# A change to a kernel

A Trainium2 kernel in raw Bass for eight cores. Each change is traced through the code before it is run; then its result is given, and at the end why.

## The inputs

From the reference program:

~~~python
kernel_name = 'mk_seq_postln_d2_jaxref_r8_3ec474'
~~~

The reference program's inputs, by name, type and shape, before any split over the cores:

~~~text
L0_attn_x: float32 [2, 1024, 128]
L0_attn_Wq: float32 [128, 128]
L0_attn_Wk: float32 [128, 128]
L0_attn_Wv: float32 [128, 128]
L0_attn_Wo: float32 [128, 128]
L0_attn_bo: float32 [128]
L0_ffn_q_w: float32 [128, 128]
L0_ffn_q_b: float32 [128]
L0_ffn_k_w: float32 [128, 64]
L0_ffn_k_b: float32 [64]
L0_ffn_v_w: float32 [128, 64]
L0_ffn_v_b: float32 [64]
L0_ffn_o_w: float32 [128, 128]
L0_ffn_o_b: float32 [128]
L0_ffn_router_w: float32 [128, 8]
L0_ffn_router_b: float32 [8]
L0_ffn_w1: float32 [8, 128, 256]
L0_ffn_b1: float32 [8, 256]
L0_ffn_w2: float32 [8, 256, 128]
L0_ffn_b2: float32 [8, 128]
L1_attn_Wq: float32 [16, 128, 64]
L1_attn_Wk: float32 [16, 128, 64]
L1_attn_Wv: float32 [16, 128, 64]
L1_attn_proj_w: float32 [128, 1024]
L1_attn_proj_b: float32 [128]
L1_ffn_gate_w: float32 [14, 128]
L1_ffn_w1: float32 [14, 128, 256]
L1_ffn_b1: float32 [14, 256]
L1_ffn_w2: float32 [14, 256, 128]
L1_ffn_b2: float32 [14, 128]
~~~

## The kernel

This version passes the check below. Parts that the changes do not touch are left out, as marked.

~~~python
from contextlib import ExitStack, contextmanager
import concourse.bass as bass
from concourse import mybir
F32 = mybir.dt.float32
F32R = mybir.dt.float32r
BF16 = mybir.dt.bfloat16
ALU = mybir.AluOpType
ACT = mybir.ActivationFunctionType
AX = mybir.AxisListType
P = 128
D = 128
B, S = 2, 1024
CORES = 8
SHARE = CORES // B
OWN = S // SHARE
OC = OWN // P
H = 16
BANK = 512
CB = BANK // P
CH = S // P
NB = S // BANK
G = 4
HG = H // G
HD = D // H
MROW = 0
# ... lines 26 to 29 left out
HS = 64
# ... lines 31 to 34 left out
class Phase:
    def __init__(self, nc, tag):
        self.nc, self.tag, self.buffers, self.semaphores = nc, tag, ExitStack(), []
    def sb(self, name, shape, dt=F32):
        return self.buffers.enter_context(self.nc.sbuf_tensor(f"{self.tag}_{name}", shape, dt))
    def sem(self, name):
        self.semaphores.append(self.nc.alloc_semaphore(name=f"{self.tag}_{name}"))
        return self.semaphores[-1]
    @contextmanager
    def block(self):
# ... lines 45 to 49 left out
class Banks:
    def __init__(self, ph, tensors):
        self.full = [ph.sem(f"bank{i}_full") for i in range(len(tensors))]
        self.free = [ph.sem(f"bank{i}_free") for i in range(len(tensors))]
        self.tensors = tensors
    def place(self, n):
        return n % len(self.tensors), n // len(self.tensors)
    def claim(self, pe, place):
        b, i = place
        if i:
            pe.wait_ge(self.free[b], i)
        return self.tensors[b]
    def filled(self, eng, place):
        b, i = place
        eng.wait_ge(self.full[b], i + 1)
        return self.tensors[b]
    def read(self, eng, place):
        b, i = place
        eng.wait_ge(self.free[b], i + 1)
class Kept:
    def __init__(self, nc, stack):
        def sb(name, shape, dt=F32):
            return stack.enter_context(nc.sbuf_tensor(name, shape, dt))
# ... lines 73 to 79 left out
        self.ident = sb("ident_sb", [P, P])
        self.identr = sb("identr", [P, P], F32R)
# ... lines 82 to 84 left out
        self.s_out = nc.alloc_semaphore(name="output_stored")
        self.s_ex1 = nc.alloc_semaphore(name="second_experts_loaded")
# ... lines 87 to 89 left out
    def keep_warm(self, pe, times, cols=BANK, bank=7):
        for _ in range(times):
# ... lines 92 to 94 left out
class HeadBuffers:
    def __init__(self, nc, stack, later):
        def sb(name, shape, dt=F32):
            return stack.enter_context(nc.sbuf_tensor(name, shape, dt))
        self.X = later.w1[:, 0:CB, :].rearrange("p e (c d) -> p (e c) d", d=D)
        self.XT = later.w1[:, CB:, :].rearrange("p e f -> p (e f)")
        self.qp = sb("qp", [P, G, S], F32R)
        self.hw = [sb(f"hw{i}", [P, 4, P]) for i in range(2)]
        self.hb = [sb(f"hb{i}", [P, 2]) for i in range(2)]
        self.vb = [sb(f"vb{i}", [P, D]) for i in range(2)]
        self.bo = sb("bo", [P, D])
        self.ob = sb("ob", [P, 1])
# ... lines 107 to 123 stand in the diff
    def place(self, ph):
        self.mf = ph.sb("mask", [P, P])
        self.s_id, self.s_w, self.s_m, self.s_pick, self.s_zero, self.s_clear, self.s_small = (ph.sem(x) for x in (
# ... lines 127 to 132 stand in the diff
        sp.dma_start(hb.X[:, 0:CB, :], xv[:, 0:CB, :]).then_inc(self.s_x[0], 16)
        sp.dma_start(K.ident[:], t["ident"]).then_inc(self.s_id, 16)
        sp.dma_start(hb.X[:, CB:, :], xv[:, CB:, :]).then_inc(self.s_x[1], 16)
# ... lines 136 to 150 stand in the diff
        pool.wait_ge(self.s_id, 16)
        pool.tensor_copy(K.identb[:], K.ident[:])
# ... lines 153 to 164 stand in the diff
    def tensor(self, pe):
        K, hb = self.K, self.hb
        pe.wait_ge(self.s_clear, 1)
        K.keep_warm(pe, 7, BANK - P)
        pe.wait_ge(self.s_id, 16)
        for n in range(NB):
            pe.wait_ge(self.s_x[n], 16)
            for c in range(CB):
                last = pe.transpose(K.bank(6 + n)[:, P * c:P * c + P], hb.X[:, CB * n + c, :], K.ident[:])
            last.then_inc(self.s_t, 1)
        pe.wait_ge(self.s_w, 48)
def project_phase(nc, K, hb, tag, layer, queries, load=None):
    ph = Phase(nc, tag)
    banks = Banks(ph, [K.bank(i) for i in range(6)])
    s_hi = ph.sem("hi_made")
    nq = queries.shape[1]
    width = min(BANK, nq)
    units = [(0, BANK * n, BANK) for n in range(NB)] + [(1, a, width) for a in range(0, nq, width)] + \
            [(2, BANK * n, BANK) for n in range(NB)]
    if load:
        load.place(ph)
        units.sort(key=lambda u: u[1])
# ... lines 187 to 195 stand in the diff
                load.tensor(pe)
            for n, (kind, a, cols) in enumerate(units):
                w = banks.claim(pe, banks.place(n))
                if load:
                    pe.wait_ge(load.s_xt, a // BANK + 1)
                if kind < 2:
                    last = pe.matmul(w[:, 0:cols], weights[:, kind, :], (queries if kind else hb.XT)[:, a:a + cols],
                                     start=True, stop=True)
                else:
                    for c in range(CB):
                        last = pe.matmul(w[:, P * c:P * c + P], hb.XT[:, a + P * c:a + P * c + P],
                                         weights[:, kind, :], start=True, stop=True)
                last.then_inc(banks.full[n % 6], 1)
        @block.scalar
        def _(act):
            if load:
                act.wait_ge(load.s_clear, 1)
                act.activation(K.table[:, 0:1], K.maskq[:, 0:1], ACT.Identity)
                act.wait_ge(load.s_w, 48)
            for n, (kind, a, cols) in enumerate(units):
                if kind < 2:
                    w = banks.filled(act, banks.place(n))
                    act.activation(hb.hi[kind][:, a:a + cols], w[:, 0:cols], ACT.Identity,
                                   bias=bias[:, kind:kind + 1]).then_inc(s_hi, 1)
        @block.vector
        def _(dve):
            if load:
                load.vector(dve)
                dve.wait_ge(load.s_w, 48)
                dve.wait_ge(load.s_zero, 1)
            for n, (kind, a, cols) in enumerate(units):
                w = banks.filled(dve, banks.place(n))
                if kind < 2:
                    dve.wait_ge(s_hi, rounded[n])
                    last = dve.scalar_tensor_tensor(hb.lo[kind][:, a:a + cols], w[:, 0:cols], bias[:, kind:kind + 1],
                                                    hb.hi[kind][:, a:a + cols].bitcast(F32), ALU.add, ALU.subtract)
                else:
                    c = a // P
                    last = dve.tensor_tensor(
                        hb.v[:, c:c + CB].rearrange("p c g (j r) -> p c (g j) r", r=32)[:, :, :, 0:HD],
                        w.rearrange("p (c h r) -> p c h r", c=CB, r=HD),
                        vb[:].rearrange("p (h r) -> p h r", r=HD).unsqueeze(1).broadcast_to([P, CB, H, HD]), ALU.add)
                last.then_inc(banks.free[n % 6], 1)
class Job:
    def __init__(self, g, q0, qw, causal):
        self.g, self.q0, self.qw, self.causal = g, q0, qw, causal
        self.chunks = range((q0 + qw) // P if causal else CH)
        self.halves = range(2 if self.chunks[-1] >= CB else 1)
# ... lines 244 to 251 left out
    def at(self, c, i):
        w = self.width(c)
        return slice(i * w, i * w + w)
    def ends_diagonal(self, i):
        c, j, heads = self.tiles[i]
        return self.causal and P * c >= self.q0 and j + heads == HG
    def keys(self, c, x):
        return min(BANK, self.q0 + P * c + P - BANK * x) if self.causal else BANK
# ... lines 260 to 266 stand in the diff
        total = sum((HG + HG) * job.width(c) for c in job.chunks)
        for c in job.chunks:
            for i, (chunk, _, heads) in enumerate(job.tiles):
                if chunk == c:
                    timed.append((n + done / total, ("score", n, i)))
                    done += heads * job.width(c)
            lagging.append(("weigh", n, c))
            if len(lagging) > LAG:
                timed.append((n + done / total, lagging.pop(0)))
                done += HG * job.width(c)
                if n and c == LAG - 1:
                    timed.append((n + done / total, ("out", n - 1, 0)))
    timed += [(last + 1.1, weigh) for weigh in lagging] + [(last + 1.5, ("out", last, 0))]
    for n, job in enumerate(jobs):
# ... lines 281 to 306 stand in the diff
    inv = [ph.sb(f"inv{i}", [P, widest]) for i in range(2)]
    ct = [ph.sb(f"ct{i}", [P, widest]) for i in range(2)]
    dn = ph.sb("dn", [P, 2, 16])
    rd = ph.sb("rd", [P, 16])
    inverses = [ph.sb(f"inverses{i}", [P, CB * HG]) for i in range(2)]
    rh = ph.sb("rh", [P, 2, 16], F32R)
    banks = Banks(ph, [K.bank(i) for i in range(WORK)])
    tiles = [K.bank(WORK + i) for i in range(TILES)]
    o_ps = K.bank(WORK + TILES)
    s_step = ph.sem("vector_step")
    s_mx = ph.sem("half_maxima")
    s_st, s_p, s_pv, s_oe = (ph.sem(x) for x in ("scores", "exp_done", "weighed", "outputs_read"))
    s_dn, s_rd, s_rr, s_ct = (ph.sem(x) for x in (
        "denominators_spread", "reciprocals", "reciprocals_back", "context"))
    s_ctc = [ph.sem(f"context_packed{i}") for i in range(2)]
    s_ahead = ph.sem("ahead")
    steps, last = attention_steps(jobs, late), len(jobs) - 1
# ... lines 324 to 332 stand in the diff
    chunk_tiles = {}
    for (n, i), at in tile_no.items():
        chunk_tiles[n, jobs[n].tiles[i][0]] = at + 1
# ... lines 336 to 350 stand in the diff
                    sp.dma_start(dn[:, n % 2, 0:qw // 32],
                                 oe[n % OUTPUTS][ONE::32, 0:qw].rearrange("j (a f) -> j a f", a=32)).then_inc(s_dn, 16)
                if kind == "reciprocal":
                    qw = jobs[n].qw
                    sp.wait_ge(s_rd, n + 1)
                    if n:
                        banks.read(sp, work["inverse", n - 1, 0])
                    for part in range(2):
                        sp.dma_start(rr[ONE + part::32, 0:qw].bitcast(F32).rearrange("j (a f) -> j a f", a=32),
                                     rh[:, part, 0:qw // 32].bitcast(F32)).then_inc(s_rr, 16)
                if kind == "out" and n == 0:
                    for dst, src in ahead:
                        sp.dma_start(dst, src).then_inc(s_ahead, 16)
                if kind == "inverse":
                    job = jobs[n]
                    sp.wait_ge(s_ct, n + 1)
                    for j in range(HG):
                        sp.dma_start(hb.ctc[HD * (HG * job.g + j):HD * (HG * job.g + j + 1), job.q0:job.q0 + job.qw],
                                     ct[n % 2][32 * j:32 * j + HD, 0:job.qw]).then_inc(s_ctc[n % 2], 16)
            for i in range(2):
                sp.wait_ge(s_ctc[i], 16 * HG * len(jobs[i:last - late + 1:2]))
            if ahead:
                sp.wait_ge(s_ahead, 16 * len(ahead))
        @block.gpsimd
# ... lines 375 to 382 stand in the diff
                    c = jobs[n].tiles[i][0]
                    x = pr[chunk_no[n, c] % RING][:, :, jobs[n].first(c):jobs[n].first(c) + P]
                    pool.wait_ge(s_p, chunk_tiles[n, c])
                    pool.affine_select(x, x, [[0, HG], [1, P]], ALU.is_ge, zero, base=0,
                                       channel_multiplier=-1).then_inc(s_sel, 1)
                if kind == "inverse":
                    job = jobs[n]
                    banks.read(pool, work[s])
                    if n >= 2:
                        pool.wait_ge(s_ctc[n % 2], 16 * HG * (n // 2))
                    pool.tensor_tensor(ct[n % 2][:, 0:job.qw], oe[n % OUTPUTS][:, 0:job.qw], inv[n % 2][:, 0:job.qw],
                                       ALU.mult).then_inc(s_ct, 1)
        @block.scalar
        def _(act):
# ... lines 397 to 418 stand in the diff
                if kind == "score":
                    job = jobs[n]
                    c, j, heads = job.tiles[i]
                    at, a, w = tile_no[n, i], job.first(c), job.width(c)
                    act.wait_ge(s_st, at + 1)
                    if chunk_no[n, c] >= RING:
                        act.wait_ge(s_pv, chunk_no[n, c] - RING + 1)
                    act.activation(pr[chunk_no[n, c] % RING][:, j:j + heads, a:a + w],
                                   tiles[at % TILES][:, 0:heads * w].rearrange("p (j q) -> p j q", q=w),
                                   ACT.Exp, scale=scale).then_inc(s_p, 1)
                if kind == "out":
                    act.wait_ge(s_pv, chunk_no[n, jobs[n].chunks[-1]] + 1)
                    if n >= OUTPUTS:
                        act.wait_ge(s_ct, n - OUTPUTS + 1)
                    act.activation(oe[n % OUTPUTS][:, 0:jobs[n].qw], o_ps[:, 0:jobs[n].qw], ACT.Copy).then_inc(s_oe, 1)
                if kind == "pack":
                    job, w = jobs[n], banks.filled(act, work[s])
                    r = slice(32 * job.g, 32 * job.g + 32)
                    act.activation(hb.ctc[r, job.q0:job.q0 + job.qw], w[r, 0:job.qw], ACT.Copy)\
                       .then_inc(banks.free[work[s][0]], 1)
                if kind == "inverse":
                    w = banks.filled(act, work[s])
                    if n >= 2:
                        act.wait_ge(s_ct, n - 1)
                    act.activation(inv[n % 2][:, 0:jobs[n].qw], w[:, 0:jobs[n].qw], ACT.Copy)\
                       .then_inc(banks.free[work[s][0]], 1)
        @block.vector
# ... lines 446 to 458 stand in the diff
                if kind == "spread":
                    w, qw = banks.filled(dve, work[s]), jobs[n].qw
                    if n - 2 > last - late:
                        banks.filled(dve, work["pack", n - 2, 0])
                    elif n >= 2:
                        dve.wait_ge(s_ctc[n % 2], 16 * HG * (n // 2))
                    dve.tensor_tensor(ct[n % 2][:, 0:qw], oe[n % OUTPUTS][:, 0:qw], w[:, 0:qw], ALU.mult)\
                       .then_inc(banks.free[work[s][0]], 1)
                if kind == "max":
                    job = jobs[n]
                    c, x, j, heads = job.maxima[i]
                    w, keys = banks.filled(dve, work[s]), job.keys(c, x)
                    mz = hb.mz[:, n % 2]
                    if n >= 2 and i == 0:
                        banks.filled(dve, work["top", n - 2, 0])
                    dst = mx[:, n % 2, c, x, j:j + heads] if len(job.halves) == 2 else \
# ... lines 475 to 483 left out
                    last_read.then_inc(banks.free[work[s][0]], 1)
                    if len(job.halves) == 2 and i == len(job.maxima) - 1:
                        for unit in range(max(0, i - WORK + 1), i + 1):
                            banks.read(dve, work["max", n, unit])
                        dve.tensor_tensor(mz[:, 0:job.qw // P, MROW::32], mx[:, n % 2, 0:job.qw // P, 0, :],
                                          mx[:, n % 2, 0:job.qw // P, 1, :], ALU.min).then_inc(s_mx, 1)
# ... lines 490 to 497 left out
                    dve.wait_ge(s_step, 2 * n + 2)
                    dve.tensor_tensor(rh[:, 1, 0:f], rd[:, 0:f], rh[:, 0, 0:f].bitcast(F32), ALU.subtract)\
                       .then_inc(s_rd, 1)
        @block.tensor
        def _(pe):
# ... lines 503 to 529 stand in the diff
                    c, x, j, heads = job.maxima[i]
                    w, keys = banks.claim(pe, work[s]), job.keys(c, x)
# ... lines 532 to 540 stand in the diff
                                         kpad[:, job.g, j + h, BANK * x:BANK * x + keys], start=True, stop=True)
                    last.then_inc(banks.full[work[s][0]], 1)
                if kind == "score":
                    job = jobs[n]
                    c, j, heads = job.tiles[i]
                    at, a, w = tile_no[n, i], job.first(c), job.width(c)
                    if i == 0:
                        banks.read(pe, work["top", n, 0])
                    if at >= TILES:
                        pe.wait_ge(s_p, at - TILES + 1)
# ... lines 551 to 554 left out
                if kind == "weigh":
                    job, c = jobs[n], i
                    a = job.first(c)
                    if (n, c) in selected:
                        pe.wait_ge(s_sel, selected[n, c] + 1)
# ... lines 560 to 568 left out
                if kind == "sums":
                    w = banks.claim(pe, work[s])
                    pe.wait_ge(s_oe, n + 1)
                    for c in range(jobs[n].qw // P):
                        last_pass = pe.matmul(w[:, HG * c:HG * c + HG], oe[n % OUTPUTS][:, P * c:P * c + P], hb.sums[:],
                                              start=True, stop=True)
                    last_pass.then_inc(banks.full[work[s][0]], 1)
                if kind == "spread":
                    w = banks.claim(pe, work[s])
                    banks.read(pe, work["sums", n, 0])
                    for c in range(jobs[n].qw // P):
                        for j in range(HG):
                            each = inverses[n % 2][:, HG * c + j:HG * c + j + 1].broadcast_to([P, 32])
                            last_pass = pe.matmul(w[32 * j:32 * j + 32, P * c:P * c + P], each, K.ident[:],
                                                  start=True, stop=True)
                    last_pass.then_inc(banks.full[work[s][0]], 1)
                if kind == "pack":
                    w, g, qw = banks.claim(pe, work[s]), jobs[n].g, jobs[n].qw
                    banks.read(pe, work["spread", n, 0])
                    pe.matmul(w[32 * g:32 * g + 32, 0:qw], hb.pack[:], ct[n % 2][:, 0:qw], start=True,
                              stop=True).then_inc(banks.full[work[s][0]], 1)
                if kind == "inverse":
                    w = banks.claim(pe, work[s])
                    pe.wait_ge(s_rr, 32 * (n + 1))
                    pe.matmul(w[:, 0:jobs[n].qw], hb.sel[:], rr[:, 0:jobs[n].qw], start=True,
                              stop=True).then_inc(banks.full[work[s][0]], 1)
WARM = 14
def norm_phase(nc, K, tag, X, XT, add, hb=None, out=None, split=False, router=None):
    ph = Phase(nc, tag)
# ... lines 598 to 600 left out
    cols = P * cb
    bias = hb.bo[:] if add == "context" else K.pb[:]
# ... lines 603 to 609 left out
    banks = Banks(ph, [K.bank(0), K.bank(1)])
# ... lines 611 to 615 left out
    with ph.block() as block:
        @block.sync
        def _(sp):
            if out is not None:
                ov = out.rearrange("(c p) d -> p c d", p=P)
                for n in range(nb):
                    sp.wait_ge(s_x, n + 1)
                    sp.dma_start(ov[:, cb * n:cb * n + cb, :], X[:, cb * n:cb * n + cb, :]).then_inc(K.s_out, 16)
                sp.wait_ge(K.s_out, 16 * nb)
        @block.gpsimd
        def _(pool):
            for n in range(nb):
                xs = X[:, cb * n:cb * n + cb, :]
                other = xs if add == "moe" else K.acc[:] if add == "clip" else bias.unsqueeze(1).broadcast_to([P, cb, D])
                pool.tensor_tensor(z[:, n], xs, other, ALU.add).then_inc(s_z, 1)
        @block.scalar
        def _(act):
# ... lines 633 to 645 left out
            for n in range(nb):
# ... lines 647 to 649 left out
                for c in range(cb):
                    last = act.activation(X[:, cb * n + c, :], z[:, n, c, :], ACT.Identity,
                                          bias=shift[:, n % 2, c:c + 1], scale=rs[:, n % 2, c:c + 1])
# ... lines 653 to 660 left out
        def _(dve):
            steps = [0]
# ... lines 663 to 709 left out
        def _(pe):
# ... lines 711 to 739 left out
def route_phase(nc, K, hb, tag, rw):
    ph = Phase(nc, tag)
# ... lines 742 to 744 left out
    with ph.block() as block:
        @block.tensor
        def _(pe):
            pe.matmul(w, hb.hw[1][:, 3, :], hb.ctc[:, 0:OWN], start=True, stop=True).then_inc(s_y, 1)
            pe.wait_ge(s_mt, 1)
            for c in range(OC):
                pe.matmul(K.bank(6)[:, P * c:P * c + rw.shape[1]], mt[:, P * c:P * c + P], rw[:], start=True, stop=True)
        @block.scalar
        def _(act):
            act.wait_ge(s_y, 1)
            act.activation(mt[:], w, ACT.Identity, bias=hb.ob[:]).then_inc(s_mt, 1)
            act.activation(K.xh[:], w, ACT.Identity, bias=hb.ob[:]).then_inc(s_xh, 1)
        @block.vector
        def _(dve):
            dve.wait_ge(s_mt, 1)
            dve.wait_ge(s_xh, 1)
            dve.tensor_tensor(K.xl[:], mt[:], K.xh[:].bitcast(F32), ALU.subtract)
class Experts:
    def __init__(self, nc, stack, tag, experts):
        def sb(name, shape, dt=F32):
            return stack.enter_context(nc.sbuf_tensor(f"{tag}_{name}", shape, dt))
# ... lines 766 to 778 left out
def experts_phase(nc, K, ex, tag, weights, floor, plus, ahead=(), later=(), split=False):
    ph = Phase(nc, tag)
# ... lines 781 to 796 left out
    s_ahead = ph.sem("ahead")
# ... lines 798 to 800 left out
    with ph.block() as block:
        @block.sync
        def _(sp):
            for dst, src in ahead:
                sp.dma_start(dst, src).then_inc(s_ahead, 16)
            for dst, src in later:
                sp.dma_start(dst, src).then_inc(K.s_ex1, 16)
            if ahead:
                sp.wait_ge(s_ahead, 16 * len(ahead))
        @block.gpsimd
        def _(pool):
            pool.memset(comb[:], 0.0).then_inc(s_comb, 1)
            for e in range(0 if split else E):
                pool.wait_ge(s_wh, e + 1)
                pool.tensor_tensor(ex.w1l[:, e, :], ex.w1[:, e, :], ex.w1h[:, e, :].bitcast(F32),
                                   ALU.subtract).then_inc(s_ws, 1)
        @block.scalar
        def _(act):
            for e in range(0 if split else E):
                act.activation(ex.w1h[:, e, :], ex.w1[:, e, :], ACT.Copy).then_inc(s_wh, 1)
            K.load_table(act, ACT.Exp)
            act.wait_ge(s_e, 1)
            act.activation(pb[:], lg[:], ACT.Exp).then_inc(s_s, 1)
            K.load_table(act, ACT.Gelu, 1)
            for e in range(E):
                w = up_banks.filled(act, up_banks.place(e))
                if e >= 2:
                    act.wait_ge(s_dn, e - 1)
                for f in range(FC):
                    last = act.activation(hid[e % 2][:, f, :], w[:, OWN * f:OWN * f + OWN], ACT.Gelu,
                                          bias=ex.b1[:, e, f:f + 1])
                    if f < FC - 1:
                        last.then_inc(s_g, 1)
                last.then_inc(up_banks.free[e % 3], 1)
                if e == 1:
                    act.wait_ge(s_ct, 1)
                    act.activation(combt[:], K.bank(7)[:, 0:OWN].rearrange("p (c t) -> p c t", c=OC),
                                   ACT.Copy).then_inc(s_ctr, 1)
# ... lines 839 to 915 left out
class RowWeights:
    def __init__(self, nc, stack):
        def sb(name, shape):
            return stack.enter_context(nc.sbuf_tensor(name, shape, F32))
# ... lines 920 to 930 left out
def row_steps():
    timed, lagging = [], []
# ... lines 933 to 956 left out
def rows_phase(nc, K, rw, tag, scale, spare, ex, loaded):
    ph = Phase(nc, tag)
# ... lines 959 to 964 left out
    ones = ph.sb("ones", [P, HS])
    mx = ph.sb("mx", [P, 2, CB, 2])
    mz = ph.sb("mz", [P, 2, CH, P], F32R)
    ri = ph.sb("ri", [P, BANK])
    on = [ph.sb(f"on{n}", [P, BANK]) for n in range(NP)]
    vd = [nc.dram_tensor(f"{tag}_values{i}", [P * H, HS], F32).ap() for i in range(OC)]
    banks = Banks(ph, [K.bank(i) for i in range(ROW_WORK)])
# ... lines 972 to 974 left out
    s_rnd, s_qd, s_kb = ph.sem("rounded"), ph.sem("queries_hi_twice"), ph.sem("keys_hi_twice")
    s_vd, s_v, s_mx = ph.sem("values_in_dram"), ph.sem("values_in_rows"), ph.sem("half_maxima")
    s_sel, s_wh = ph.sem("masked"), ph.sem("w1_rounded")
    s_st, s_p, s_pv, s_add, s_on = (ph.sem(x) for x in ("scores", "exp_done", "weighed", "added", "normalized"))
    steps = row_steps()
    work = {s: banks.place(n) for n, s in enumerate(s for s in steps if s[0] in ROW_WORK_STEPS)}
    TILES, UNITS = len(ROW_TILES), len(ROW_MAXIMA)
# ... lines 982 to 984 left out
    with ph.block() as block:
        @block.sync
        def _(sp):
            for kind, n, i in steps:
                if kind == "project" and i == 1:
                    sp.wait_ge(s_rnd, 8 * n + 4)
                    sp.dma_start(qa[n][HS:P, :].bitcast(F32), qa[n][0:HS, :].bitcast(F32)).then_inc(s_qd, 16)
                if kind == "project" and i == 3:
                    sp.wait_ge(s_rnd, 8 * n + 8)
                    sp.dma_start(kb[n][0:HS, :].bitcast(F32), ka[n][0:HS, :].bitcast(F32)).then_inc(s_kb, 16)
                if kind == "project" and i == 5:
                    for h in range(2):
                        banks.read(sp, work["project", n, 4 + h])
                    sp.dma_start(vd[n].rearrange("(x i) k -> x (i k)", i=H), vs[:]).then_inc(s_vd, 16)
                    sp.wait_ge(s_vd, 16 * (n + 1))
                    sp.dma_start(v[n], vd[n].rearrange("(c p) k -> p c k", p=P)).then_inc(s_v, 16)
        @block.gpsimd
        def _(pool):
            pool.memset(mz[:].bitcast(F32), 0.0).then_inc(s_const, 1)
            pool.memset(ones[:], 1.0).then_inc(s_const, 1)
            pool.wait_ge(s_const, 2)
            for i in range(OC):
                pool.memset(kb[i][HS:HS + 1, :].bitcast(F32), 1.0).then_inc(s_one, 1)
            pool.wait_ge(s_one, OC)
            zero, e = pool.to_reg(0.0), 0
            for n in range(NP):
                for c in range(CH):
                    x = (pr[c] if c else ps[n % 2])[:, 0:P]
                    pool.wait_ge(s_p, TILES * n + chunk_tiles[c])
                    pool.affine_select(x, x, [[1, P]], ALU.is_ge, zero, base=0, channel_multiplier=-1).then_inc(s_sel, 1)
                    if n and c < CH - 2 and e < ex.n:
                        if e == 0:
                            pool.wait_ge(K.s_ex1, loaded)
                        pool.tensor_copy(ex.w1h[:, e, :], ex.w1[:, e, :]).then_inc(s_wh, 1)
                        pool.wait_ge(s_wh, e + 1)
                        pool.tensor_tensor(ex.w1l[:, e, :], ex.w1[:, e, :], ex.w1h[:, e, :].bitcast(F32), ALU.subtract)
                        e += 1
        @block.scalar
        def _(act):
            K.load_table(act, ACT.Exp)
            for s in steps:
# ... lines 1026 to 1043 left out
                if kind == "score":
                    c, x = ROW_TILES[i]
                    a, b = row_tile(c, x)
                    at = TILES * n + i
# ... lines 1048 to 1053 left out
                    dst = pr[c][:, a - P * c:b - P * c] if c else ps[n % 2][:, a:b]
                    act.activation(dst, tiles[at % ROW_SCORES][:, 0:b - a], ACT.Exp, scale=scale).then_inc(s_p, 1)
        @block.vector
        def _(dve):
            dve.wait_ge(s_const, 2)
            for s in steps:
                kind, n, i = s
                if kind == "project" and ROW_PROJECTIONS[i][0] != "v":
                    what, h = ROW_PROJECTIONS[i]
                    w = banks.filled(dve, work[s])
                    hi, lo, rows = (ka, ka, slice(HS, P)) if what == "k" else (qa, qb, slice(0, HS))
# ... lines 1065 to 1070 left out
                if kind == "max":
# ... lines 1072 to 1075 left out
                    w, cols = banks.filled(dve, work[s]), min(BANK, P * (c + 1) - BANK * x)
                    dst = mx[:, n % 2, c - CB, x:x + 1] if c >= CB else mz[:, n % 2, c, HS:HS + 1]
# ... lines 1078 to 1109 left out
        def _(pe):
            for s in steps:
# ... lines 1112 to 1123 left out
                if kind == "max":
                    c, x = ROW_MAXIMA[i]
                    w, cols = banks.claim(pe, work[s]), min(BANK, P * (c + 1) - BANK * x)
# ... lines 1127 to 1145 left out
                if kind == "score":
                    c, x = ROW_TILES[i]
                    a, b = row_tile(c, x)
                    at, pair, s0 = TILES * n + i, n // 2, S * (n % 2)
# ... lines 1150 to 1153 left out
                    if at >= ROW_SCORES:
                        pe.wait_ge(s_p, at - ROW_SCORES + 1)
# ... lines 1156 to 1160 left out
                if kind == "weigh":
                    pe.wait_ge(s_sel, CH * n + i + 1)
# ... lines 1163 to 1172 left out
                if kind == "denominators":
# ... lines 1174 to 1181 left out
                    last.then_inc(banks.full[work[s][0]], 1)
                if kind == "out":
# ... lines 1184 to 1191 left out
                    last.then_inc(banks.full[work[s][0]], 1)
def build(nc, t):
    with ExitStack() as stack:
        K = Kept(nc, stack)
        ex0 = Experts(nc, stack, "ex0", E0)
        layer0 = ExitStack()
        hb = HeadBuffers(nc, layer0, ex0)
        project_phase(nc, K, hb, "project0", 0, hb.XT, Load(K, hb, t))
        small = [(hb.hw[1][:], t["hw1"]), (hb.hb[1][:], t["hb1"]), (hb.vb[1][:], t["vb1"].partition_broadcast(P)),
                 (hb.bo[:], t["bo0"].partition_broadcast(P)), (hb.ob[:], t["ob1"]), (hb.own[:], t["own"]),
# ... lines 1202 to 1212 stand in the diff
        with ExitStack() as layer1:
            ex1 = Experts(nc, layer1, "ex1", E1)
            rw = RowWeights(nc, layer1)
            second = ex1.loads(t, 1)
            ex1.split_buffers(nc, layer1)
            with ExitStack() as moe0:
                ex0.split_buffers(nc, moe0)
                experts_phase(nc, K, ex0, "moe0", K.router[0], 0.0, 1e-8, later=second,
                              ahead=[(rw.wq[:], t["wq2"]), (rw.wk[:], t["wk2"]),
# ... lines 1222 to 1227 left out
CAUSAL_ORDER = [(0, BANK, 0)] + [(BANK, BANK, g) for g in range(G)] + [(0, BANK, g) for g in range(1, G)]
def kernel(**inputs):
# ... lines 1230 to 1234 left out
    def head_columns(w, stride, hd):
        out = np.zeros(w.shape[:-1] + (H, HD), f32)
        out[..., :hd] = w.reshape(w.shape[:-1] + (H, stride))[..., :hd]
        return out.reshape(w.shape[:-1] + (H * HD,))
    def head_weights(wk, bk, wq, bq, wv, bv, wo, hd):
        return (np.stack([head_columns(wk, hd, hd), head_columns(wq, HD, hd), head_columns(wv, hd, hd),
                          head_columns(wo.T, hd, hd).T], axis=1),
                np.stack([head_columns(bk, hd, hd), head_columns(bq, HD, hd)], axis=1), head_columns(bv, hd, hd))
# ... lines 1243 to 1257 stand in the diff
                                 a["L0_ffn_v_b"], a["L0_ffn_o_w"][:lat], HD // 2)
    wq, wk, wv = (a[f"L1_attn_W{x}"].transpose(1, 0, 2) for x in "qkv")
# ... lines 1260 to 1268 stand in the diff
        "hw0": hw0, "hb0": hb0, "vb0": vb0, "bo0": a["L0_attn_bo"],
        "hw1": hw1, "hb1": hb1, "vb1": vb1, "ob1": a["L0_ffn_o_b"].reshape(D, 1),
        "rw0": a["L0_ffn_router_w"],
        "rb0": a["L0_ffn_router_b"],
        "rank0": np.tile(np.arange(E0, 0, -1, dtype=f32), (P, 1)),
        "wq2": wq.reshape(D, H * HS),
# ... lines 1275 to 1280 left out
        "rank1": np.tile(np.arange(E1, 0, -1, dtype=f32), (P, 1)),
    }
    for n, layer in enumerate(("L0_ffn", "L1_ffn")):
# ... lines 1284 to 1302 left out
~~~

## The check

Each version is built for the chip and then run in the instruction-level simulator with its race detector on. The run must end, and the outputs must be finite and agree with the reference within bounds. A version can fail by a data race, a semaphore race, a deadlock, NaN or inf, wrong values, a read of memory that it has not written, or a refusal by the build. The simulator fills memory that was never written with NaN and refuses most reads of bytes that still belong to an earlier tile.

## Change 1, to the kernel above

~~~diff
--- before.py
+++ after.py
@@ -107,17 +107,34 @@
         self.own = sb("own_sb", [P, SHARE])
         self.sums = sb("sums_sb", [P, HG])
         self.pack = sb("pack_sb", [P, 32])
-        self.rows = sb("rows_sb", [P, HG])
-        self.onerow = sb("onerow_sb", [P, HG + 1])
         self.hi = [sb(f"{x}hi", [P, S], F32R) for x in "kq"]
         self.lo = [sb(f"{x}lo", [P, S], F32R) for x in "kq"]
-        self.pick = sb("pick", [P, 4, G, P], F32R)
+        self.s_strip = [[[nc.alloc_semaphore(name=f"strips{layer}_{g}_{x}") for x in range(NB)] for g in range(G)]
+                        for layer in range(2)]
         self.kpad = sb("kpad", [P, G, HG, S], F32R)
         self.v = sb("v", [P, CH, G, P])
         self.mz = sb("mz", [P, 2, CB, P], F32R)
         self.rr = sb("rr", [P, BANK], F32R)
         self.sel = sb("sel_sb", [P, P], F32R)
         self.ctc = sb("ctc", [P, S])
+def copy_strips(sp, hb, layer, g, x, nq):
+    a = slice(BANK * x, BANK * x + BANK)
+    for j in range(HG):
+        head = slice(HD * (HG * g + j), HD * (HG * g + j) + HD)
+        for n, src in enumerate((hb.hi[0], hb.lo[0], hb.hi[0])):
+            r = 32 * j + HD * (n + 1)
+            sp.dma_start(hb.kpad[r:r + HD, g, j, a].bitcast(F32), src[head, a].bitcast(F32))\
+              .then_inc(hb.s_strip[layer][g][x], 16)
+    if BANK * x < nq:
+        a = slice(BANK * x, min(BANK * x + BANK, nq))
+        for j in range(HG):
+            head = slice(HD * (HG * g + j), HD * (HG * g + j) + HD)
+            for n, src in enumerate((hb.hi[1], hb.hi[1], hb.lo[1])):
+                r = 32 * j + HD * (n + 1)
+                sp.dma_start(hb.qp[r:r + HD, g, a].bitcast(F32), src[head, a].bitcast(F32))\
+                  .then_inc(hb.s_strip[layer][g][x], 16)
+def strips_copied(x, nq):
+    return 16 * (6 if BANK * x < nq else 3) * HG
 class Load:
     def __init__(self, K, hb, t):
         self.K, self.hb, self.t = K, hb, t
@@ -127,6 +144,7 @@
             "identity", "weights", "masks", "rounded_constants", "zeros", "mask_cleared", "constants"))
         self.s_x = [ph.sem(f"x{n}") for n in range(NB)]
         self.s_t, self.s_xt = ph.sem("transposed"), ph.sem("transposes_out")
+        self.s_planes, self.s_queries = ph.sem("first_planes_cleared"), ph.sem("queries_cleared")
     def sync(self, sp):
         K, hb, t = self.K, self.hb, self.t
         xv = t["x"].rearrange("(c p) d -> p c d", p=P)
@@ -136,15 +154,18 @@
         for dst, src in [(hb.hw[0][:], t["hw0"]), (hb.hb[0][:], t["hb0"]), (hb.vb[0][:], t["vb0"].partition_broadcast(P))]:
             sp.dma_start(dst, src).then_inc(self.s_w, 16)
         sp.dma_start(self.mf[:], t["mask"]).then_inc(self.s_m, 16)
-        small = [(hb.onerow[:], t["onerow"]), (hb.rows[:], t["rows"]), (hb.sums[:], t["sums"]), (hb.pack[:], t["pack"])]
-        for dst, src in small:
+        for dst, src in [(hb.sums[:], t["sums"]), (hb.pack[:], t["pack"])]:
             sp.dma_start(dst, src).then_inc(self.s_small, 16)
-        sp.wait_ge(self.s_small, 16 * len(small))
     def gpsimd(self, pool):
+        pool.memset(self.hb.qp[:].bitcast(F32), 0.0).then_inc(self.s_queries, 1)
         pool.memset(self.hb.v[:], 0.0).then_inc(self.s_zero, 1)
         pool.wait_ge(self.s_zero, 1)
         pool.memset(self.hb.v[:].rearrange("p c g (j r) -> p (c g j) r", r=32)[:, :, ONE:ONE + 1], 1.0)
-        t, rounded = self.t, [(self.hb.pick, "pick"), (self.K.identr, "ident"), (self.hb.sel, "sel")]
+        t, rounded = self.t, [(self.K.identr, "ident"), (self.hb.sel, "sel")]
+        pool.wait_ge(self.s_planes, 1)
+        for j in range(HG):
+            r = slice(32 * j + MROW, 32 * j + MROW + 1)
+            pool.dma_start(self.hb.kpad[r, 0, j, :], t["ones"]).then_inc(self.s_pick, 16)
         for dst, name in rounded:
             pool.dma_start(dst[:], t[name]).then_inc(self.s_pick, 16)
         K, hb = self.K, self.hb
@@ -153,12 +174,13 @@
         pool.wait_ge(self.s_m, 16)
         pool.wait_ge(self.s_clear, 1)
         pool.tensor_copy(K.maskq[:, BANK - P:], self.mf[:])
-        pool.wait_ge(self.s_pick, 16 * len(rounded))
+        pool.wait_ge(self.s_pick, 16 * (len(rounded) + HG))
     def vector(self, dve):
         K, hb = self.K, self.hb
         dve.memset(K.maskq[:], 0.0).then_inc(self.s_clear, 1)
         dve.memset(hb.mz[:].bitcast(F32), 0.0)
         dve.memset(hb.rr[:].bitcast(F32), 0.0)
+        dve.memset(hb.kpad[:, 0].bitcast(F32), 0.0).then_inc(self.s_planes, 1)
         for n in range(NB):
             dve.wait_ge(self.s_t, n + 1)
             dve.tensor_copy(hb.XT[:, BANK * n:BANK * n + BANK], K.bank(6 + n)).then_inc(self.s_xt, 1)
@@ -187,9 +209,26 @@
     weights, bias, vb = hb.hw[layer], hb.hb[layer], hb.vb[layer]
     rounded = [sum(kind < 2 for kind, _, _ in units[:n + 1]) for n in range(len(units))]
     with ph.block() as block:
-        if load:
-            block.sync(load.sync)
-            block.gpsimd(load.gpsimd)
+        @block.sync
+        def _(sp):
+            if load:
+                load.sync(sp)
+                sp.wait_ge(load.s_queries, 1)
+                sp.wait_ge(load.s_planes, 1)
+            for x in range(NB):
+                for n, (kind, a, cols) in enumerate(units):
+                    if kind < 2 and a == BANK * x:
+                        banks.read(sp, banks.place(n))
+                copy_strips(sp, hb, layer, 0, x, nq)
+            if load:
+                sp.wait_ge(load.s_small, 32)
+        @block.gpsimd
+        def _(pool):
+            if load:
+                load.gpsimd(pool)
+            else:
+                for j in range(HG):
+                    pool.memset(hb.qp[32 * j + MROW:32 * j + MROW + 1, :, 0:nq].bitcast(F32), 0.0)
         @block.tensor
         def _(pe):
             if load:
@@ -260,7 +299,7 @@
     def diagonal(self, c, x):
         return self.causal and BANK * x + self.keys(c, x) == self.q0 + P * c + P
 def attention_steps(jobs, late):
-    timed, made, last = [], set(), len(jobs) - 1
+    timed, last = [], len(jobs) - 1
     lagging = []
     for n in range(last + 1):
         job, done = jobs[n], 0
@@ -281,26 +320,20 @@
         count = len(job.maxima)
         timed += [(n - 1 + MAX_FROM + (MAX_TO - MAX_FROM) * (i + 0.5) / count, ("max", n, i)) for i in range(count)]
         timed.append((n - 1 + TOP_AT, ("top", n, 0)))
-        for x in job.halves:
-            if (job.g, x) not in made:
-                made.add((job.g, x))
-                timed.append((n - 2 + KEYS_AT + 0.1 * x, ("keys", job.g, x)))
-        timed.append((n - 2 + KEYS_AT + 0.25, ("queries", n, 0)))
         if n <= last - late:
             timed += [(n + 2 + RECIPROCAL_AT, ("reciprocal", n, 0)), (n + INVERSE_AT, ("inverse", n, 0))]
         else:
             timed += [(n + at, (kind, n, 0)) for kind, at in (("sums", 1.6), ("spread", 1.7), ("pack", 1.8))]
     return [s for _, s in sorted(timed, key=lambda x: x[0])]
-MAX_FROM, MAX_TO, TOP_AT, KEYS_AT, RECIPROCAL_AT, INVERSE_AT = -0.3, 0.7, 0.8, 0.0, 0.1, 2.6
+MAX_FROM, MAX_TO, TOP_AT, RECIPROCAL_AT, INVERSE_AT = -0.3, 0.7, 0.8, 0.1, 2.6
 LAG = 2
-WORK_STEPS = ("max", "top", "keys", "queries", "inverse", "sums", "spread", "pack")
+WORK_STEPS = ("max", "top", "inverse", "sums", "spread", "pack")
 WORK, TILES = 4, 3
 RING, OUTPUTS = 3, 4
-def attention_phase(nc, K, hb, tag, jobs, scale, late, ahead=(), clear=False):
+def attention_phase(nc, K, hb, tag, layer, jobs, scale, late, ahead=(), clear=False):
     ph = Phase(nc, tag)
     kpad, qp, v, rr = hb.kpad, hb.qp, hb.v, hb.rr
     widest = max(job.qw for job in jobs)
-    kc = [ph.sb(f"kc{i}", [P, BANK], F32R) for i in range(2)]
     pr = [ph.sb(f"pr{i}", [P, HG, widest]) for i in range(RING)]
     mx = ph.sb("mx", [P, 2, CB, 2, HG])
     oe = [ph.sb(f"oe{i}", [P, widest]) for i in range(OUTPUTS)]
@@ -324,9 +357,7 @@
     work = {s: banks.place(n) for n, s in enumerate(s for s in steps if s[0] in WORK_STEPS)}
     tile_no = {s[1:]: n for n, s in enumerate(s for s in steps if s[0] == "score")}
     chunk_no = {s[1:]: n for n, s in enumerate(s for s in steps if s[0] == "weigh")}
-    keys_no = {s[1:]: n for n, s in enumerate(s for s in steps if s[0] == "keys")}
-    s_kd = [ph.sem(f"keys_padded{i}") for i in range(len(keys_no))]
-    DIRECT = len(jobs[0].halves)
+    nq = max(job.q0 + job.qw for job in jobs)
     selected = {(s[1], jobs[s[1]].tiles[s[2]][0]): at for at, s in enumerate(
         s for s in steps if s[0] == "score" and jobs[s[1]].ends_diagonal(s[2]))}
     s_sel, s_clear = ph.sem("masked"), ph.sem("planes_cleared")
@@ -336,15 +367,15 @@
     with ph.block() as block:
         @block.sync
         def _(sp):
+            for g in range(1, G):
+                if clear:
+                    sp.wait_ge(s_clear, g)
+                    for j in range(HG):
+                        r = slice(32 * j + MROW, 32 * j + MROW + 1)
+                        sp.dma_start(kpad[r, g, j, :].bitcast(F32), kpad[r, 0, j, :].bitcast(F32)).then_inc(hb.s_strip[layer][g][0], 16)
+                for x in range(NB):
+                    copy_strips(sp, hb, layer, g, x, nq)
             for kind, n, i in steps:
-                if kind == "keys" and keys_no[n, i] >= DIRECT:
-                    at, a = keys_no[n, i], slice(BANK * i, BANK * i + BANK)
-                    banks.read(sp, work[kind, n, i])
-                    if clear:
-                        sp.wait_ge(s_clear, at - DIRECT + 1)
-                    for j in range(HG):
-                        r = slice(32 * j, 32 * j + 32)
-                        sp.dma_start(kpad[r, n, j, a].bitcast(F32), kc[at % 2][r, :].bitcast(F32)).then_inc(s_kd[at], 16)
                 if kind == "out" and n <= last - late:
                     qw = jobs[n].qw
                     sp.wait_ge(s_oe, n + 1)
@@ -375,8 +406,8 @@
         def _(pool):
             zero = pool.to_reg(0.0)
             if clear:
-                for g, x in [k for k in keys_no if keys_no[k] >= DIRECT]:
-                    pool.memset(kpad[:, g, :, BANK * x:BANK * x + BANK].bitcast(F32), 0.0).then_inc(s_clear, 1)
+                for g in range(1, G):
+                    pool.memset(kpad[:, g].bitcast(F32), 0.0).then_inc(s_clear, 1)
             for s in steps:
                 kind, n, i = s
                 if kind == "score" and jobs[n].ends_diagonal(i):
@@ -397,22 +428,7 @@
             K.load_table(act, ACT.Exp)
             for s in steps:
                 kind, n, i = s
-                if kind == "keys":
-                    at = keys_no[n, i]
-                    if at == 0:
-                        w = banks.filled(act, work[s])
-                        for j in range(HG):
-                            act.activation(kpad[:, n, j, BANK * i:BANK * i + BANK], w, ACT.Identity,
-                                           bias=hb.onerow[:, j:j + 1], scale=hb.rows[:, j:j + 1]).then_inc(s_kd[at], 1)
-                        act.wait_ge(s_kd[at], HG)
-                        act.sem_inc(banks.free[work[s][0]], 1)
-                    elif at >= DIRECT:
-                        w = banks.filled(act, work[s])
-                        if at >= DIRECT + 2:
-                            act.wait_ge(s_kd[at - 2], 16 * HG)
-                        act.activation(kc[at % 2][:], w, ACT.Identity,
-                                       bias=hb.onerow[:, HG:]).then_inc(banks.free[work[s][0]], 1)
-                if kind in ("queries", "top"):
+                if kind == "top":
                     job, w = jobs[n], banks.filled(act, work[s])
                     act.activation(qp[:, job.g, job.q0:job.q0 + job.qw], w[:, 0:job.qw], ACT.Copy)\
                        .then_inc(banks.free[work[s][0]], 1)
@@ -446,13 +462,6 @@
         def _(dve):
             for s in steps:
                 kind, n, i = s
-                if kind == "keys" and 0 < keys_no[n, i] < DIRECT:
-                    w, at = banks.filled(dve, work[s]), keys_no[n, i]
-                    for j in range(HG):
-                        dve.tensor_scalar(kpad[:, n, j, BANK * i:BANK * i + BANK], w, hb.rows[:, j:j + 1],
-                                          hb.onerow[:, j:j + 1], ALU.mult, ALU.add).then_inc(s_kd[at], 1)
-                    dve.wait_ge(s_kd[at], HG)
-                    dve.sem_inc(banks.free[work[s][0]], 1)
                 if kind == "sums":
                     w, cols = banks.filled(dve, work[s]), HG * (jobs[n].qw // P)
                     dve.reciprocal(inverses[n % 2][:, 0:cols], w[:, 0:cols]).then_inc(banks.free[work[s][0]], 1)
@@ -503,27 +512,18 @@
             pairs = 0
             for s in steps:
                 kind, n, i = s
-                if kind == "keys":
-                    w = banks.claim(pe, work[s])
-                    pe.matmul(w, hb.pick[:, 0, n], hb.hi[0][:, BANK * i:BANK * i + BANK], start=True, stop=False)
-                    pe.matmul(w, hb.pick[:, 1, n], hb.lo[0][:, BANK * i:BANK * i + BANK], start=False,
-                              stop=True).then_inc(banks.full[work[s][0]], 1)
-                if kind in ("queries", "top"):
+                if kind == "top":
                     job, w = jobs[n], banks.claim(pe, work[s])
-                    a = slice(job.q0, job.q0 + job.qw)
-                    if kind == "top" and len(job.halves) == 2:
+                    if len(job.halves) == 2:
                         pairs += 1
                         pe.wait_ge(s_mx, pairs)
-                    elif kind == "top":
+                    else:
                         for unit in range(max(0, len(job.maxima) - WORK), len(job.maxima)):
                             banks.read(pe, work["max", n, unit])
-                    pe.matmul(w[:, 0:job.qw], hb.pick[:, 2, job.g], hb.hi[1][:, a], start=True, stop=False)
-                    last_pass = pe.matmul(w[:, 0:job.qw], hb.pick[:, 3, job.g], hb.lo[1][:, a], start=False,
-                                          stop=kind == "queries")
-                    if kind == "top":
-                        for c in range(job.qw // P):
-                            last_pass = pe.matmul(w[:, P * c:P * c + P], hb.mz[:, n % 2, c, :], K.identr[:], start=False,
-                                                  stop=c == job.qw // P - 1)
+                    pe.matmul(w[:, 0:job.qw], K.identr[:], qp[:, job.g, job.q0:job.q0 + job.qw], start=True, stop=False)
+                    for c in range(job.qw // P):
+                        last_pass = pe.matmul(w[:, P * c:P * c + P], hb.mz[:, n % 2, c, :], K.identr[:], start=False,
+                                              stop=c == job.qw // P - 1)
                     last_pass.then_inc(banks.full[work[s][0]], 1)
                 if kind == "max":
                     job = jobs[n]
@@ -532,9 +532,9 @@
                     if n + i == 0:
                         K.keep_warm(pe, 14 if clear else 5)
                     if i == 0:
-                        banks.read(pe, work["queries", n, 0])
-                        for y in job.halves:
-                            pe.wait_ge(s_kd[keys_no[job.g, y]], HG if keys_no[job.g, y] < DIRECT else 16 * HG)
+                        for y in sorted({job.q0 // BANK, *job.halves}):
+                            ones = 16 * HG if clear and job.g and not y else 0
+                            pe.wait_ge(hb.s_strip[layer][job.g][y], strips_copied(y, nq) + ones)
                     for h in range(heads):
                         q = job.q0 + P * c
                         last = pe.matmul(w[:, keys * h:keys * h + keys], qp[:, job.g, q:q + P],
@@ -1202,11 +1202,11 @@
                  (K.pb[:], t["pb2"].partition_broadcast(P))]
         for i, (w, b, rank) in enumerate(K.router):
             small += [(w[:], t[f"rw{i}"]), (b[:], t[f"rb{i}"].partition_broadcast(P)), (rank[:], t[f"rank{i}"])]
-        attention_phase(nc, K, hb, "attn0", [Job(g, q0, qw, True) for q0, qw, g in CAUSAL_ORDER], HD ** -0.5, 3, small,
+        attention_phase(nc, K, hb, "attn0", 0, [Job(g, q0, qw, True) for q0, qw, g in CAUSAL_ORDER], HD ** -0.5, 3, small,
                         clear=True)
         norm_phase(nc, K, "norm0", hb.X, hb.XT, "context", hb=hb)
         project_phase(nc, K, hb, "project1", 1, K.xto[:])
-        attention_phase(nc, K, hb, "attn1", [Job(g, 0, OWN, False) for g in range(G)], (HD // 2) ** -0.5, 2,
+        attention_phase(nc, K, hb, "attn1", 1, [Job(g, 0, OWN, False) for g in range(G)], (HD // 2) ** -0.5, 2,
                         ex0.loads(t, 0))
         route_phase(nc, K, hb, "route0", K.router[0][0])
         layer0.close()
@@ -1243,15 +1243,6 @@
     zero = np.zeros(D, f32)
     rows = np.arange(P)
     later = rows[:, None] < rows[None, :]
-    pick = np.zeros((P, 4, G, P), f32)
-    for g in range(G):
-        for j in range(HG):
-            for r in range(HD):
-                src, dst = HD * (HG * g + j) + r, 32 * j + r
-                pick[src, 0, g, [dst + HD, dst + 3 * HD]] = 1.0
-                pick[src, 1, g, dst + 2 * HD] = 1.0
-                pick[src, 2, g, [dst + HD, dst + 2 * HD]] = 1.0
-                pick[src, 3, g, dst + 3 * HD] = 1.0
     hw0, hb0, vb0 = head_weights(a["L0_attn_Wk"], zero, a["L0_attn_Wq"], zero, a["L0_attn_Wv"], zero, a["L0_attn_Wo"], HD)
     lat = D // 2
     hw1, hb1, vb1 = head_weights(a["L0_ffn_k_w"], a["L0_ffn_k_b"], a["L0_ffn_q_w"], a["L0_ffn_q_b"], a["L0_ffn_v_w"],
@@ -1260,9 +1251,7 @@
     arrays = {
         "ident": np.eye(P, dtype=f32),
         "mask": np.where(later, f32(-BIG), f32(0.0)),
-        "rows": (rows[:, None] // 32 == np.arange(HG)).astype(f32),
-        "onerow": np.stack([rows == 32 * j + MROW for j in range(HG)] + [rows % 32 == MROW], axis=1).astype(f32),
-        "pick": pick,
+        "ones": np.ones((1, S), f32),
         "sel": ((rows[:, None] // 32 == rows[None, :] // 32) & (rows[:, None] % 32 // 2 == ONE // 2)).astype(f32),
         "sums": ((rows[:, None] // 32 == np.arange(HG)) & (rows[:, None] % 32 == ONE)).astype(f32),
         "pack": ((rows[:, None] // 32 == np.arange(32) // HD) & (rows[:, None] % 32 == np.arange(32) % HD)).astype(f32),
~~~

### Trace

1. The diff, hunk by hunk.
 - HeadBuffers: `rows`, `onerow` and `pick` go; 16 semaphores `s_strip[layer][g][x]` come; `copy_strips` and `strips_copied` are new.
 - Load: new `s_planes` and `s_queries`. Of the small constants, SP loads only `sums` and `pack`. Pool zeroes `qp` and loads ones rows into `kpad` plane 0. DVE zeroes plane 0.
 - project_phase: SP copies group 0's strips; in layer 1 Pool zeroes the MROW rows of `qp`.
 - attention_steps and attention_phase: steps "keys" and "queries", `kc` and `s_kd` go. SP copies groups 1 to 3, Pool clears whole planes, "top" reads `qp` through `identr`, and "max" waits on `s_strip`.
 - build and kernel: a `layer` argument, a "ones" array, and no pick/rows/onerow arrays.

2. Layout. With HD = 128/16 = 8 and HG = 4, the old `pick` sent key hi to 32j+8 and 32j+24, and lo to 32j+16. `copy_strips` uses `(hb.hi[0], hb.lo[0], hb.hi[0])` at `r = 32 * j + HD * (n + 1)`: 8, 16, 24. Queries were hi, hi, lo and are `(hb.hi[1], hb.hi[1], hb.lo[1])`. Source partitions are 8(4g+j)..+8, as in `pick`. The layouts agree.

3. Are all other rows of `kpad` defined? Plane 0 is zeroed by `dve.memset(hb.kpad[:, 0]...)`, planes 1 to 3 by Pool in attn0. Plane j of group g then holds head j's strips in rows 32j+8..32j+31 and a one in row 32j, with zeros elsewhere. Row 32j was the one that `onerow[:, j]` set. `qp` is zeroed whole, so rows 32j..32j+7 start at 0. No byte stays unwritten.

4. Ordering of the plane 0 setup. DVE's memset increments `s_planes`; Pool waits for it before its four ones DMAs, and SP before `copy_strips`. Pool writes partition 32j, SP 32j+8..32j+31: disjoint. SP also waits `s_queries` before touching `qp`. DVE's memsets come before any DVE wait and Pool's `qp` memset is its first instruction, so neither wait closes a cycle. Pool's closing wait is 16·(2+4) = 96, the total of two constants and four rows. The ones DMA goes from F32 to F32R on the Pool queue, where the Trainium skill's DMA page allows casts; the shapes are [1, 1024] on both sides.

5. Do the copies see finished hi and lo? In project0 the sorted units are (0,0),(1,0),(2,0),(0,512),(1,512),(2,512). For x = 0, SP reads places 0 and 1; for x = 1, places 3 and 4, each `free` ≥ 1. DVE increments `free` on its `lo` write, after `dve.wait_ge(s_hi, rounded[n])`, so ACT's `hi` is also covered. In project1, nq = 256 and units are (0,0),(0,512),(1,0),(2,0),(2,512): x = 0 reads places 0 and 2, x = 1 reads place 1. Every needed unit is selected.

6. Counts. Layer 0, nq = 1024: each x gives 24 DMAs, 24·16 = 384, and `strips_copied` is 16·6·4 = 384. For g ≥ 1 four ones copies add 64 to `s_strip[0][g][0]`; `ones = 16 * HG if clear and job.g and not y` gives 448. Layer 1: x = 0 gives 384 and x = 1 only keys, 192; the function returns the same because 512 < 256 is false. Every wait is for the full total of its semaphore, so no partial completion can satisfy it. The intermixed increments on a shared semaphore are harmless for that reason.

7. Which copies does each job wait for? Job 0 is (0,512,g0): halves {0}, so y = 0. Job 1 is (512,512,g0): y = 0, 1. Jobs (512,512,1..3): both. The last ones, (0,512,1..3): y = 0, already complete. Causal chunks below 4 use only keys below 512, so y = 0 suffices for job 0. In layer 1 each job waits for y = 0 and 1. Thus all 16 semaphores are waited for by PE before their phase ends, which also protects `hi` and `lo` from project1's rewrites and the buffers from `layer0.close()`.

8. Attention setup in attn0. Pool clears planes 1, 2, 3 with no wait ahead of it, incrementing `s_clear` to g. SP waits for g, then copies the ones row from plane 0, whose load Pool finished in the previous block. Block lines 45 to 49 are left out; ordering across phases already carries `XT`, `v` and `identr`. Partitions of the ones and strip copies differ. SP issues 3·52 = 156 DMAs before its steps; their only waits are on Pool, so delay is the effect, not a cycle.

9. "top". It computes identr.T @ qp plus transposes of `mz`. Could it read `qp` before the strips land? PE's "max" with i = 0 of the same job precedes it and holds the wait. Could ACT overwrite `qp` early? ACT waits `banks.filled` of the top, and MATMULs complete in program order, so the max and top readers are done. The accumulation starts with one `start=True` over 0:qw on all 128 rows, then start=False pieces in the same bank; the bits are set, so they add. Row 32j is 0 before the addition, so the maximum lands there exactly as before.

10. Is row 32j zero in layer 1? attn0's tops left maxima there. `pool.memset(hb.qp[32 * j + MROW:32 * j + MROW + 1, :, 0:nq]...)` clears columns 0..255 of all four groups inside project1; SP's concurrent strips touch other partitions. attn1 jobs use columns 0..255 only. `kpad` keeps its ones from layer 0, since strips overwrite only rows 8 to 31 of each block, so passing `clear=False` is sound.

11. Removed waits. `banks.read(pe, work["queries", n, 0])` and `s_kd` guarded `qp` and `kpad`; step 7's waits replace them. `work` is renumbered by the same filtered list on every engine, so claims and frees stay consistent; each remaining work kind still has one filler and one freeing increment. The DVE's max reading and the top's wait over the last WORK units are untouched, and DVE works in order.

12. During attn0, can ACT's top write overlap a strip still in flight? Job 0 writes g0 columns 0..511 after y = 0; the possible in-flight strip is columns 512..1023. Disjoint.

13. Build side. `pick` (8 KiB per partition), `kc` and small tiles leave, and nothing in SBUF is added. Sixteen semaphores come while eight `s_kd` per attention phase go; the total cannot be formed from the printed lines. Strip DMAs issue from SP with both sides bitcast to F32, so no cast is asked of the hardware path. No printed line still names `hb.rows`, `hb.onerow` or `hb.pick[` with the old indices: `hb.pack` is separate, and the host `rows` is a local array.

14. Weighing. No fault follows from the printed lines. The riskiest new access is PE's read of `kpad` and `qp` behind DMAs issued in an earlier phase; `pe.wait_ge(hb.s_strip[layer][job.g][y], strips_copied(y, nq) + ones)` closes it with exact totals. The forecast is a pass, with residual doubt over the semaphore budget and left-out block code.

Verdict before the run: it passes the check (chance of passing: 84 in 100).

### Result

The version passed the check. It also gave the right result on a Trainium2 chip.

## Why change 1 passed

A near version failed with a semaphore race:

~~~text
SemaphoreRace: PE (I-1634) waits for semaphore $141 attn0_ones_rows >= 64, which can be met by SP (I-249) (incremented it to 16), SP (I-250) (incremented it to 32), SP (I-251) (incremented it to 48), SP (I-252) (incremented it to 64) and also by SP (I-252) (incremented it to 64), SP (I-302) (incremented it to 80), SP (I-303) (incremented it to 96), SP (I-304) (incremented it to 112): on hardware the wait may pass after either.
~~~

From that version to this one:

~~~diff
--- before.py
+++ after.py
@@ -361,5 +361,5 @@
     selected = {(s[1], jobs[s[1]].tiles[s[2]][0]): at for at, s in enumerate(
         s for s in steps if s[0] == "score" and jobs[s[1]].ends_diagonal(s[2]))}
-    s_sel, s_clear, s_ones = ph.sem("masked"), ph.sem("planes_cleared"), ph.sem("ones_rows")
+    s_sel, s_clear = ph.sem("masked"), ph.sem("planes_cleared")
     chunk_tiles = {}
     for (n, i), at in tile_no.items():
@@ -373,5 +373,5 @@
                     for j in range(HG):
                         r = slice(32 * j + MROW, 32 * j + MROW + 1)
-                        sp.dma_start(kpad[r, g, j, :].bitcast(F32), kpad[r, 0, j, :].bitcast(F32)).then_inc(s_ones, 16)
+                        sp.dma_start(kpad[r, g, j, :].bitcast(F32), kpad[r, 0, j, :].bitcast(F32)).then_inc(hb.s_strip[layer][g][0], 16)
                 for x in range(NB):
                     copy_strips(sp, hb, layer, g, x, nq)
@@ -534,7 +534,6 @@
                     if i == 0:
                         for y in sorted({job.q0 // BANK, *job.halves}):
-                            pe.wait_ge(hb.s_strip[layer][job.g][y], strips_copied(y, nq))
-                        if clear and job.g:
-                            pe.wait_ge(s_ones, 16 * HG * job.g)
+                            ones = 16 * HG if clear and job.g and not y else 0
+                            pe.wait_ge(hb.s_strip[layer][job.g][y], strips_copied(y, nq) + ones)
                     for h in range(heads):
                         q = job.q0 + P * c
~~~

Groups 1 to 3 get their ones rows and strips by DMAs that SP issues back to back in attn0, and PE must see one group complete while later groups are still in flight. The near version counted all twelve ones rows on one `s_ones` and let PE wait for `16 * HG * job.g`, which is 64 for group 1. The message shows the defect: that 64 can be met by I-249 to I-252, or by a set that includes I-302 to I-304. Those three are group 2's rows: SP increments `s_ones` only for the ones rows, four to a group, and group 1's 48 strip DMAs and one wait stand between I-252 and I-302. Three of group 1's ones rows could then still be missing.

The deciding rule comes from the skill page on DMA: completion is not FIFO per issuing engine, so a count below the full total, shared by DMAs in flight together, does not say which one landed. The message applies it.

Here the ones rows increment `hb.s_strip[layer][g][0]`, and PE waits for `strips_copied(y, nq) + ones`, 384 + 64 = 448. That is everything this semaphore ever receives, so no increment can stand in for another. Groups without added rows wait for 384, and x = 1 in layer 1 for 192: full totals too. No chip run of the near version is shown.

The trace in hindsight. The forecast was right. Step 6 decided it: "Every wait is for the full total of its semaphore", with 384, 448 and 192, which recount correctly from 24, 28 and 12 DMAs of 16. Step 7 supplies the other half, that each group and half has its own semaphore and PE waits for all 16. Step 13 undercounts: with `s_planes` and `s_queries`, eighteen semaphores come, not sixteen. Step 8 rested on the left-out block lines for order between phases, and step 13 left the semaphore total open; the pass settles both for the build and the simulator, and the right result on the chip supports them for that run.

To carry over. When compute waits on part of a batch of DMAs, check that each wait asks for the full total its semaphore receives, as with one semaphore per group and half here, or that every increment it does not count is ordered after the wait or after the increments it counts. A running total over groups on a shared semaphore can be met by a later group's DMAs.
